# A change to a kernel

A Trainium2 kernel in Tile. Each change is traced through the code before it is run; then its result is given, and at the end why.

## The inputs

The reference program's inputs, by name, type and shape:

~~~text
x: float32 [16, 1024, 128]
adj: int32 [16, 1024, 1024]
L0_gnn_kernel_1: float32 [128, 256]
L0_gnn_bias_1: float32 [256]
L0_gnn_gamma_1: float32 [256]
L0_gnn_beta_1: float32 [256]
L0_gnn_kernel_2: float32 [256, 128]
L0_gnn_bias_2: float32 [128]
L0_gnn_gamma_2: float32 [128]
L0_gnn_beta_2: float32 [128]
L1_gnn_W: float32 [128, 128]
L1_gnn_a: float32 [256]
L2_gnn_a_0: float32 [128, 1]
L2_gnn_a_1: float32 [128, 1]
L2_gnn_a_2: float32 [128, 1]
L2_gnn_a_3: float32 [128, 1]
L3_gnn_W: float32 [128, 128]
L3_gnn_a: float32 [256, 1]
~~~

## The kernel

This version passes the check below. Parts that the changes do not touch are left out, as marked.

~~~python
from contextlib import ExitStack
import concourse.bass as bass
import concourse.tile as tile
from concourse import mybir
from concourse.masks import make_identity
from concourse._compat import with_exitstack
F32 = mybir.dt.float32
F32R = mybir.dt.float32r
BF16 = mybir.dt.bfloat16
I32 = mybir.dt.int32
U16 = mybir.dt.uint16
F16 = mybir.dt.float16
AF = mybir.ActivationFunctionType
ALU = mybir.AluOpType
AX = mybir.AxisListType
PSUM = bass.MemoryType.PSUM
P = 128
NEG = -(2.0**100)
MASKED = -(2.0**98)
LOWEST = -3.0e38
FAR = 2.0**100
OPEN = 2.0**98
HIGHEST = 3.0e38
# ... lines 24 to 29 stand in the diff
def gnn_stack(ctx: ExitStack, tc: tile.TileContext, x, adj, k1, b1, g1, be1, k2, b2, g2, be2,
              w1, a1, e0, e1, e2, e3, w3, a3, out):
    nc = tc.nc
    B, N, D = x.shape
    NB = N // P
    C0 = k1.shape[1]
    CB = C0 // P
    HW = 512
    NH = N // HW
    HB = HW // P
    WX = D + 1
    WG = HW // WX
    const = ctx.enter_context(tc.tile_pool(name="const", bufs=1))
    banks = ExitStack()
    big = [banks.enter_context(tc.tile_pool(name="big_w", bufs=2, space=PSUM))]
    def ps_big(name):
        return big[0].tile([P, N], F32, tag="big", name=name)
    def ps_small(name):
        return ps_big(name)[:, :HW]
    ident = const.tile([P, P], F32, name="ident")
    make_identity(nc, ident)
    ident_h = const.tile([P, P], F16, name="ident_h")
    nc.vector.tensor_copy(ident_h, ident)
    ones = const.tile([P, P], F32, name="ones")
    nc.vector.memset(ones, 1.0)
    mhalf = const.tile([P, NB], F32, name="mhalf")
    nc.vector.memset(mhalf, -0.5)
    bn2 = const.tile([P, 2], F32, name="bn2")
# ... lines 58 to 63 stand in the diff
        nc.tensor.transpose(t[:, :P], src, ident)
        dst = pool.tile([P, P], F32, name=name)
        nc.vector.tensor_copy(dst, t[:, :P])
        return dst
    def people_weights(sp, tag=""):
        k1_sb = sp.tile([P, C0], F32, name=f"k1_sb{tag}")
        nc.scalar.dma_start(k1_sb, k1)
        k2_sb = sp.tile([P, CB, P], F32, name=f"k2_sb{tag}")
        nc.scalar.dma_start(k2_sb, k2.rearrange("(cb c) o -> c cb o", c=P))
        cols1 = sp.tile([P, 3, CB], F32, name=f"cols1{tag}")
        for n, v in enumerate((b1, g1, be1)):
            nc.scalar.dma_start(cols1[:, n, :], v.rearrange("(cb c) -> c cb", c=P))
        cols2 = sp.tile([P, 3], F32, name=f"cols2{tag}")
        for n, v in enumerate((b2, g2, be2)):
            nc.scalar.dma_start(cols2[:, n : n + 1], v.rearrange("(c o) -> c o", o=1))
        k1t = [transposed(sp, k1_sb[:, cb * P : (cb + 1) * P], f"k1t{cb}{tag}") for cb in range(CB)]
        st1 = sp.tile([P, CB, B * NH, 6], F32, name=f"st1{tag}")
        return k1_sb, k2_sb, k1t, cols1, cols2, st1
    stat = ExitStack()
    sp = stat.enter_context(tc.tile_pool(name="stat", bufs=1))
    first = people_weights(sp)
    k1_sb, st1 = first[0], first[5]
    w1_sb = sp.tile([P, P], F32, name="w1_sb")
    nc.scalar.dma_start(w1_sb, w1)
    w3_sb = sp.tile([P, P], F32, name="w3_sb")
    nc.scalar.dma_start(w3_sb, w3)
    a1_sb = sp.tile([P, 2], F32, name="a1_sb")
    nc.scalar.dma_start(a1_sb, a1.rearrange("(t o) -> o t", o=P))
    a3_sb = sp.tile([P, 2], F32, name="a3_sb")
    nc.scalar.dma_start(a3_sb, a3.rearrange("(t o) u -> o (t u)", o=P))
    edge = const.tile([P, 4], F32, name="edge")
    for n, v in enumerate((e0, e1, e2, e3)):
        nc.scalar.dma_start(edge[:, n : n + 1], v)
    edge_n = const.tile([P, 1], F32, name="edge_n")
    nc.vector.tensor_scalar_mul(edge_n, edge[:, 0:1], -1.0)
    w1t = transposed(sp, w1_sb, "w1t")
    w3t = transposed(sp, w3_sb, "w3t")
    def score_weights(w_in_out, w_out_in, a_sb, name):
        t = ps_small(f"{name}_ps")
        nc.tensor.matmul(t[:, 0:2], w_out_in, a_sb, start=True, stop=True)
        ext = const.tile([P, WX], F32, name=f"{name}_x")
        nc.vector.tensor_copy(ext[:, :P], w_in_out)
        nc.vector.tensor_copy(ext[:, P : P + 1], t[:, 0:1])
        cols = const.tile([P, 1], F32, name=f"{name}_c")
# ... lines 108 to 123 stand in the diff
        for n in range(NB):
            nc.vector.bn_stats(st[:, n, :], xs[:, n, :])
        for n in range(NB):
            nc.vector.bn_aggr(mv[:, n, :], st[:, n, :])
        va = pool.tile([P, NB], F32, tag="ln_va", name=f"va_{tagged}")
        nc.gpsimd.tensor_scalar_add(va, mv[:, :, 1], LN_EPS)
        rstd = pool.tile([P, NB], F32, tag="ln_rs", name=f"rs_{tagged}")
        nc.gpsimd.tensor_tensor(rstd, va, mhalf, ALU.pow)
        sh = pool.tile([P, NB], F32, tag="ln_sh", name=f"sh_{tagged}")
        nc.vector.scalar_tensor_tensor(sh, mv[:, :, 0], -1.0, rstd, ALU.mult, ALU.mult)
        return rstd, sh
    banks.close()
    with tc.tile_pool(name="bank", bufs=2, space=PSUM) as bank, \
            tc.tile_pool(name="pair", bufs=3, space=PSUM) as pair, tc.tile_pool(name="pf", bufs=2) as pf, tc.tile_pool(name="pf_a", bufs=4 * NB) as pf_a, \
            tc.tile_pool(name="pf_t", bufs=2 * NB) as pf_t:
        def rows_of(t):
            return t.rearrange("p (k d) -> p k d", d=D)
        def ps_bank(name, dtype=F32, cols=HW):
            return bank.tile([P, cols], dtype, tag="bank", name=name)
        def in_halves(dst, src, w):
            hi, lo = dst[:, :, :w], dst[:, :, w : 2 * w]
            nc.scalar.activation(hi, src, AF.Copy, scale=1.0 / LEFT)
            nc.vector.scalar_tensor_tensor(lo, hi, -LEFT, src, ALU.mult, ALU.add)
# ... lines 147 to 149 left out
        def bring(b, res):
            res["x"] = pf.tile([P, N], F32, tag="xb", bufs=3, name=f"xb{b}")
            nc.sync.dma_start(rows_of(res["x"]), x[b].rearrange("(k p) d -> p k d", p=P))
            res["a"] = []
            for j in range(NB):
                a = pf_a.tile([P, N], F16, tag="a", name=f"a{b}_{j}")
                nc.gpsimd.dma_start(a, adj[b, j * P : (j + 1) * P, :])
                res["a"].append(a)
        def load(b, res, behind):
            xb = res["x"]
            x3 = rows_of(xb)
            with tc.issue_after(behind) if behind else ExitStack():
                rstd, sh = normed(x3, pf, f"a{b}")
            for n in range(NB):
                nc.scalar.activation(x3[:, n, :], x3[:, n, :], AF.Identity, bias=sh[:, n : n + 1],
                                     scale=rstd[:, n : n + 1])
            nc.vector.tensor_scalar(xb, xb, 0.0, LEFT, ALU.max, ALU.mult)
            hx = pf.tile([P, NB, 2 * D + 1], F16, tag="hx", name=f"hx{b}")
            in_halves(hx, x3, D)
            nc.gpsimd.memset(hx[:, :, 2 * D :], 1.0)
            res["h"] = hx
        def turned(b, res):
            deg = pf.tile([P, NB], F32, tag="deg", name=f"deg{b}")
            res["at"] = []
            for i in range(NB):
                t = ps_bank(f"at{b}_{i}", F16, N)
                for j in range(NB):
                    nc.tensor.transpose(t[:, j * P : (j + 1) * P],
                                        res["a"][j][:, i * P : (i + 1) * P], ident_h)
# ... lines 179 to 184 stand in the diff
            res["deg"], res["rdeg"] = deg, rdeg
        def product(acc, left, n, right):
            for m in range(NB):
                nc.tensor.matmul(acc, left[m][:, n * P : (n + 1) * P], right[:, m, :],
                                 start=(m == 0), stop=(m == NB - 1))
        def first_product(b, res):
            r = pf.tile([P, NB, D], F32, tag="r", name=f"r{b}")
            count = pf.tile([P, NB], F32, tag="count", name=f"count{b}")
            for c in range(0, NB, 2):
                t = pair.tile([P, 2, HW], F32, tag="pair", name=f"racc{b}_{c}")
                for k in range(2):
                    product(t[:, k, : 2 * D + 1], res["a"], c + k, res["h"])
                last = joined(r[:, c : c + 2], t, D)
                nc.vector.tensor_tensor(count[:, c : c + 2], res["deg"][:, c : c + 2], t[:, :, 2 * D],
                                        ALU.subtract)
            res["last"] = last
            many = pf.tile([P, NB], F32, tag="many", name=f"many{b}")
            nc.vector.tensor_scalar(many, res["deg"], N + 0.5, None, ALU.is_gt)
            nc.vector.scalar_tensor_tensor(odd[:, b * NB : (b + 1) * NB], count, 0.5, many, ALU.is_gt, ALU.max)
            nc.vector.tensor_tensor(r, r, res["rdeg"].unsqueeze(2).to_broadcast([P, NB, D]), ALU.mult)
            res["r"] = r
            rd = pf.tile([P, NB], F32, tag="rd", name=f"rd{b}")
            nc.vector.tensor_scalar_mul(rd, res["rdeg"], LEFT * UP)
            rr = pf.tile([P, NB, WX], F32, tag="rr", bufs=1, name=f"rr{b}")
            nc.vector.tensor_tensor(rr[:, :, :D], r, rd.unsqueeze(2).to_broadcast([P, NB, D]), ALU.mult)
            nc.vector.tensor_copy(rr[:, :, D], rd)
            rx = pf.tile([P, NB, 2 * WX], F16, tag="rx", name=f"rx{b}")
            in_halves(rx, rr, WX)
            res["rx"] = rx
        def rows_turned(dst, src, name, scale=1.0):
            for hf in range(NH):
                t = ps_bank(f"{name}_{hf}")
                for k in range(HB):
                    nc.tensor.transpose(t[:, k * P : (k + 1) * P], src[:, hf * HB + k, :D], ident)
                nc.scalar.activation(dst[:, hf * HW : (hf + 1) * HW], t, AF.Copy, scale=scale)
        def second_products(b, res):
            rs = pf.tile([P, N], F32, tag="rs", name=f"rs{b}")
            rows_turned(rs, res["r"], f"rn{b}")
            g = pf.tile([P, NB, WX], F32, tag="g", name=f"g{b}")
            for i in range(0, NB, 2):
                t = pair.tile([P, 2, HW], F32, tag="pair", name=f"gacc{b}_{i}")
                for k in range(2):
                    product(t[:, k, : 2 * WX], res["at"], i + k, res["rx"])
                joined(g[:, i : i + 2], t, WX)
            for cb in range(CB):
                for hf in range(NH):
                    t = ps_bank(f"reg{b}_{cb}_{hf}")
# ... lines 232 to 237 stand in the diff
            t = ps_bank(f"qt{b}")
            nc.tensor.transpose(t[:NB, :P], g[:, :, D], ident)
            qt = pf.tile([NB, P], F32, tag="qt", name=f"qt{b}")
            nc.scalar.activation(qt, t[:NB, :P], AF.Copy, scale=1.0 / UP)
            nc.scalar.dma_start(q_all[b : b + 1, :].rearrange("o (k c) -> o k c", c=P), qt)
        state = [{} for _ in range(B)]
# ... lines 244 to 246 left out
        for b in range(B + 1):
            if b + 2 < B:
                bring(b + 2, state[b + 2])
            if b < B:
                turned(b, state[b])
                first_product(b, state[b])
            if b + 1 < B:
                load(b + 1, state[b + 1], state[b]["last"])
            if b:
# ... lines 256 to 270 stand in the diff
            def rstd_of(var, n, name):
                v = pn.tile([P, n], F32, name=f"{name}_v")
                nc.gpsimd.tensor_scalar_add(v, var, BN_EPS)
                rs = pn.tile([P, n], F32, name=f"{name}_r")
                nc.gpsimd.tensor_tensor(rs, v, mhalf[:, :n], ALU.pow)
# ... lines 276 to 280 left out
            nc.vector.tensor_tensor(mean1, mv1[:, :, 0], cols1[:, 0, :], ALU.add)
            s1 = pn.tile([P, CB], F32, name="s1")
            nc.vector.tensor_tensor(s1, rstd_of(mv1[:, :, 1], CB, "bn1"), cols1[:, 1, :], ALU.mult)
            v1 = pn.tile([P, CB], F32, name="v1")
            nc.vector.tensor_tensor(v1, cols1[:, 0, :], mean1, ALU.subtract)
            nc.vector.tensor_tensor(v1, v1, s1, ALU.mult)
            nc.vector.tensor_tensor(v1, v1, cols1[:, 2, :], ALU.add)
            kc_ps, u_ps = ps_small("kc_ps"), ps_small("u_ps")
# ... lines 289 to 317 left out
            nc.vector.tensor_tensor(bn2[:, 0:1], rstd_of(mv2[:, 1:2], 1, "bn2"), cols2[:, 1:2], ALU.mult)
# ... lines 319 to 322 left out
    def general():
        xg = [arm.enter_context(tc.tile_pool(name=f"keep{b}", bufs=1)).tile([P, N], F32, name=f"xg{b}")
              for b in range(B)]
        stat = ExitStack()
        sp = stat.enter_context(tc.tile_pool(name="stat_g", bufs=1))
        weights = people_weights(sp, "_g")
        k1_sb, st1 = weights[0], weights[5]
        def norm_relu(xs, pool, tagged, h_bufs=2):
# ... lines 331 to 343 left out
            for n in range(NB):
                nc.scalar.activation(h[:, n, :], xs[:, n, :], AF.Relu,
                                     bias=sh[:, n : n + 1], scale=rstd[:, n : n + 1])
            return h
        qt = sp.tile([NB, B, P], F32, name="qt")
        with tc.tile_pool(name="pa", bufs=2) as pa, tc.tile_pool(name="pa_rows", bufs=10) as rows:
            def load(b):
                xb = pa.tile([P, NB, D], F32, tag="xb", name=f"xb{b}")
# ... lines 352 to 354 left out
                    a = rows.tile([P, N], I32, tag="adj", name=f"adj{b}_{j}")
# ... lines 356 to 365 left out
            for b in range(B):
# ... lines 367 to 371 left out
                for i in range(NB):
# ... lines 373 to 381 left out
                    rc = pa.tile([P, 1], F32, tag="rc", bufs=4, name=f"rc{b}_{i}")
                    nc.vector.reciprocal(rc, cs)
                    rv = pa.tile([P, 1], F32, tag="rv", bufs=4, name=f"rv{b}_{i}")
# ... lines 385 to 432 left out
        pb = arm.enter_context(tc.tile_pool(name="pb", bufs=2))
        rows = arm.enter_context(tc.tile_pool(name="pb_rows", bufs=2))
        code_p = arm.enter_context(tc.tile_pool(name="code", bufs=2 * NB))
        def attend(b, layer, values, score, finish):
            sums = pb.tile([P, NB], F32, tag="sums", name=f"sums{b}_{layer}")
            tops = pb.tile([P, NB], F32, tag="tops", name=f"tops{b}_{layer}")
            pts = {}
            def turn(n, p):
                hf, k = divmod(n, HB)
                if k == 0:
                    pts[hf] = pb.tile([P, NB, HW], F32, tag="pt", name=f"pt{b}_{layer}_{hf}")
                t = ps_big(f"ptp{b}_{layer}_{n}")
                for m in range(NB):
                    nc.tensor.transpose(t[:, m * P : (m + 1) * P], p[:, m * P : (m + 1) * P], ident)
                nc.scalar.copy(pts[hf][:, :, k * P : (k + 1) * P], t.rearrange("p (m n) -> p m n", n=P))
            def gather(hf):
                acc = ps_small(f"acc{b}_{layer}_{hf}")
                for m in range(NB):
                    nc.tensor.matmul(acc, values[:, m, :], pts[hf][:, m, :],
                                     start=(m == 0), stop=(m == NB - 1))
                ot = pb.tile([P, HW], F32, tag="ot", name=f"ot{b}_{layer}_{hf}")
                nc.scalar.copy(ot, acc)
                t = ps_small(f"on{b}_{layer}_{hf}")
                for k in range(HB):
                    nc.tensor.transpose(t[:, k * P : (k + 1) * P], ot[:, k * P : (k + 1) * P], ident)
                sl = slice(hf * HB, (hf + 1) * HB)
                rc = pb.tile([P, HB], F32, tag="rc", name=f"rc{b}_{layer}_{hf}")
                nc.vector.reciprocal(rc, sums[:, sl])
                finish(hf, t.rearrange("p (k d) -> p k d", d=D), rc, tops[:, sl])
            last = None
            for n in range(NB + 1):
                if n < NB:
                    p, nm = score(n, tops[:, n : n + 1], f"{b}_{layer}_{n}")
                    nc.scalar.activation(p, p, AF.Exp, bias=nm, accum_out=sums[:, n : n + 1])
                if n > 1 and (n - 1) % HB == 0:
                    gather((n - 1) // HB - 1)
                if last is not None:
                    turn(*last)
                last = (n, p)
                yield
            gather(NH - 1)
            yield
# ... lines 475 to 478 left out
            ht = pb.tile([P, N], F32, tag="ht", bufs=3, name=f"ht{tagged}")
# ... lines 480 to 490 left out
        def gat(b, layer, xs, codes, weights, masked, finish):
            w, wdst = weights
            h = norm_relu(xs, pb, f"{b}_{layer}", 3)
            ht = transposed_rows(h, f"{b}_{layer}")
            wh = pb.tile([P, NB, D], F32, tag="h", bufs=3, name=f"wh{b}_{layer}")
            src = pb.tile([P, NB], F32, tag="src", name=f"src{b}_{layer}")
            n = 0
            while n < NB:
                t = ps_big(f"whp{b}_{layer}_{n}").rearrange("p (g c) -> p g c", c=HW)
                for g in range(NH):
                    k = min(WG, NB - n)
                    for m in range(k):
                        nc.tensor.matmul(t[:, g, m * WX : (m + 1) * WX],
                                         ht[:, (n + m) * P : (n + m + 1) * P], w, start=True, stop=True)
                    if k:
                        tk = t[:, g, : k * WX].rearrange("p (m c) -> p m c", c=WX)
                        nc.scalar.copy(wh[:, n : n + k, :], tk[:, :, :D])
                        nc.vector.tensor_copy(src[:, n : n + k], tk[:, :, D])
                    n += k
            t = ps_big(f"dstp{b}_{layer}")
            for hf in range(NH):
                nc.tensor.matmul(t[:, hf * HW : (hf + 1) * HW], wdst, ht[:, hf * HW : (hf + 1) * HW],
                                 start=True, stop=True)
            dst = pb.tile([P, N], F32, tag="ht", bufs=3, name=f"dst{b}_{layer}")
            nc.scalar.copy(dst, t)
            def score(n, top, tagged):
                mb = rows.tile([P, N], BF16, tag="mb", name=f"mb{tagged}")
                nc.vector.tensor_scalar(mb, codes(n), 0.0, NEG, masked, ALU.mult)
                z = rows.tile([P, N], F32, tag="z", bufs=4, name=f"z{tagged}")
                nc.vector.tensor_tensor_reduce(z, dst, mb, 1.0, LOWEST, ALU.add, ALU.max, accum_out=top)
                ny = pb.tile([P, 1], F32, tag="ny", bufs=8, name=f"ny{tagged}")
                nc.vector.tensor_scalar(ny, top, -1.0, src[:, n : n + 1], ALU.mult, ALU.subtract)
                nc.scalar.activation(z, z, AF.Identity, bias=src[:, n : n + 1])
                nc.vector.scalar_tensor_tensor(z, z, SLOPE, z, ALU.mult, ALU.max)
                return z, neg_leaky(ny, tagged)
            yield from attend(b, layer, wh, score, finish)
        def add_people(b):
            xb = rows.tile([P, N], F32, tag="z", bufs=4, name=f"xc{b}")
# ... lines 529 to 535 left out
        def layers(b):
            add_people(b)
            xs = xg[b].rearrange("p (k d) -> p k d", d=D)
# ... lines 539 to 541 left out
                    a = rows.tile([P, N], I32, tag="adj", name=f"ad{b}_{n}")
# ... lines 543 to 546 left out
            def finish1(hf, o, rc, top):
                rv = pb.tile([P, HB], F32, tag="rv", name=f"rv{b}_{hf}")
                nc.vector.scalar_tensor_tensor(rv, top, MASKED, rc, ALU.is_gt, ALU.mult)
                for k in range(HB):
                    n = hf * HB + k
                    nc.vector.scalar_tensor_tensor(xs[:, n, :], o[:, k, :], rv[:, k : k + 1], xs[:, n, :],
                                                   ALU.mult, ALU.add)
            yield from gat(b, 1, xs, codes, gat1, ALU.is_equal, finish1)
            h = norm_relu(xs, pb, f"{b}_2", 3)
            ht = transposed_rows(h, f"{b}_2")
            def score2(n, top, tagged):
                c = codes(n)
                hk = pb.tile([P, 4, P], F32, tag="hk", name=f"hk{tagged}")
                for k in range(4):
                    nc.scalar.activation(hk[:, k, :], ht[:, n * P : (n + 1) * P], AF.Copy,
                                         scale=edge[:, k : k + 1])
# ... lines 563 to 581 left out
            def finish2(hf, o, rc, top):
                for k in range(HB):
                    n = hf * HB + k
                    nc.vector.scalar_tensor_tensor(xs[:, n, :], o[:, k, :], rc[:, k : k + 1], xs[:, n, :],
                                                   ALU.mult, ALU.add)
            yield from attend(b, 2, h, score2, finish2)
            def finish3(hf, o, rc, top):
                y = pb.tile([P, HB, D], F32, tag="y", name=f"y{b}_{hf}")
                for k in range(HB):
                    nc.vector.tensor_scalar_mul(y[:, k, :], o[:, k, :], rc[:, k : k + 1])
                m = pb.tile([P, HB, D], F32, tag="m", name=f"m{b}_{hf}")
                nc.vector.tensor_scalar_min(m, y, 0.0)
                nc.scalar.activation(m, m, AF.Exp)
                xh = xs[:, hf * HB : (hf + 1) * HB, :]
                nc.vector.scalar_tensor_tensor(m, m, -1.0, xh, ALU.add, ALU.add)
                nc.vector.scalar_tensor_tensor(xh, y, 0.0, m, ALU.max, ALU.add)
                nc.sync.dma_start(
                    out[b, hf * HW : (hf + 1) * HW, :].rearrange("(k p) d -> p k d", p=P), xh)
            yield from gat(b, 3, xs, codes, gat3, ALU.is_le, finish3)
        behind = 6
        running, b = [], 0
        while running or b < B:
            if b < B and len(running) < 2 and (not running or running[0][1] > behind):
                running.append([layers(b), 0])
                b += 1
            for r in list(running):
                r[1] += 1
                if next(r[0], r) is r:
                    running.remove(r)
    def spread_pair(b, u, pool):
        ub = pool.tile([B, P], F32, tag="ub", name=f"ub{b}")
        nc.vector.tensor_scalar_mul(ub, u[:B], ident[:B, b : b + 1])
        return ub, lambda hf: q_all[:, hf * HW : (hf + 1) * HW]
# ... lines 615 to 617 left out
        return g
    def people_of(b, pool):
        return pool.tile([P, N], F32, tag="people", name=f"people{b}")
    def done(b, people):
        nc.scalar.dma_start(people_far[b], people)
# ... lines 623 to 636 stand in the diff
    HW = 512
# ... lines 638 to 659 stand in the diff
        def norm(b, layer, xs, res):
            tg = f"{b}_{layer}"
            st = pc.tile([P, NB, 6], F32, tag="ln_st", bufs=3, name=f"st{tg}")
            mv = pc.tile([P, NB, 2], F32, tag="ln_mv", bufs=3, name=f"mv{tg}")
            for n in range(NB):
                nc.vector.bn_stats(st[:, n, :], xs[:, n, :])
            for n in range(NB):
                nc.vector.bn_aggr(mv[:, n, :], st[:, n, :])
            va = pc.tile([P, NB], F32, tag="ln_va", name=f"va{tg}")
            nc.gpsimd.tensor_scalar_add(va, mv[:, :, 1], LN_EPS)
            rstd = pc.tile([P, NB], F32, tag="ln_rs", name=f"rs{tg}")
            nc.gpsimd.tensor_tensor(rstd, va, mhalf, ALU.pow)
# ... lines 672 to 678 stand in the diff
            yield
# ... lines 680 to 689 stand in the diff
            pts = {}
# ... lines 691 to 697 stand in the diff
                evacuated(n, pts[hf][:, :, k * P : (k + 1) * P], t.rearrange("p (m n) -> p m n", n=P))
            def gather(hf):
                acc = ps_small(f"acc{b}_{layer}_{hf}")
# ... lines 701 to 707 stand in the diff
                    nc.tensor.transpose(t[:, k * P : (k + 1) * P], ot[:, k * P : (k + 1) * P], ident)
# ... lines 709 to 715 stand in the diff
                    y, low = score(n, lows[:, n : n + 1], f"{b}_{layer}_{n}")
                    nc.scalar.activation(y, y, AF.Exp, bias=low, scale=-1.0,
                                         accum_out=sums[:, n : n + 1])
                if n > 1 and (n - 1) % HB == 0:
                    gather((n - 1) // HB - 1)
                if last is not None:
                    turn(*last)
                last = (n, y)
# ... lines 724 to 773 stand in the diff
            t = ps_big(f"x1_{b}")
            for n in range(NB):
                nc.tensor.transpose(t[:, n * P : (n + 1) * P], xg[:, n * P : (n + 1) * P], ident)
# ... lines 777 to 827 stand in the diff
                nc.vector.scalar_tensor_tensor(m, m, -1.0, xh, ALU.add, ALU.add)
# ... lines 829 to 845 stand in the diff
def kernel(**inputs):
    import numpy as _np
    import concourse.bacc as _bacc
    import concourse.tile as _tile
    from concourse import mybir as _mybir
    from concourse.bass_utils import run_bass_kernel_spmd as _run
    nc = _bacc.Bacc("TRN2", target_bir_lowering=False, num_devices=1)
    arrays, args = {}, []
    for name in _INS:
        a = _np.ascontiguousarray(inputs[name])
        arrays[f"in_{name}_dram"] = a
        args.append(nc.dram_tensor(f"in_{name}_dram", a.shape, _mybir.dt.from_np(a.dtype), kind="ExternalInput").ap())
    shape = inputs['x'].shape
    args.append(nc.dram_tensor("out_0_dram", shape, _mybir.dt.float32, kind="ExternalOutput").ap())
# ... lines 860 to 863 left out
~~~

## The check

Each version is built for the chip and then run in the instruction-level simulator with its race detector on. The run must end, and the outputs must be finite and agree with the reference within bounds. A version can fail by a data race, a semaphore race, a deadlock, NaN or inf, wrong values, a read of memory that it has not written, or a refusal by the build. The simulator fills memory that was never written with NaN and refuses most reads of bytes that still belong to an earlier tile. Tile gives a tile its slot at its first write; tiles of one tag take their slots in the order in which the code first writes them, while other ready work may be reordered; a deadlock over slots is found when the kernel is built.

## Change 1, to the kernel above

~~~diff
--- before.py
+++ after.py
@@ -24,6 +24,8 @@
 SLOPE = 0.2
 LEFT = 2.0**11
 UP = 2.0**10
+MOST = 31.0
+WIDEST = 10.0
 LN_EPS = 1e-5
 BN_EPS = 1e-3
 @with_exitstack
@@ -58,6 +60,7 @@
     flag = const.tile([1, 1], I32, name="flag")
     far = ctx.enter_context(tc.tile_pool(name="far", bufs=1, space=bass.MemoryType.DRAM))
     g_far = [far.tile([P, N], F32, name=f"g_far{b}") for b in range(B)]
+    at_far = [far.tile([NB, P, N], F16, name=f"at_far{b}") for b in range(B)]
     people_far = [far.tile([P, N], F32, name=f"people_far{b}") for b in range(B)]
     def transposed(pool, src, name):
         t = ps_small(f"{name}_ps")
@@ -108,16 +111,25 @@
         nc.vector.tensor_copy(cols, t[:, 1:2])
         wide = const.tile([P, P], F32, name=f"{name}_w")
         nc.vector.tensor_scalar_mul(wide, ones, cols)
-        ext_n = const.tile([P, WX], F32, name=f"{name}_xn")
-        nc.vector.tensor_copy(ext_n[:, :P], w_in_out)
-        nc.vector.tensor_scalar_mul(ext_n[:, P : P + 1], t[:, 0:1], -1.0)
-        wide_n = const.tile([P, P], F32, name=f"{name}_wn")
-        nc.vector.tensor_scalar_mul(wide_n, wide, -1.0)
-        return (ext, wide), (ext_n, wide_n)
-    gat1, gat1_n = score_weights(w1t, w1_sb, a1_sb, "gat1")
-    gat3, gat3_n = score_weights(w3_sb, w3t, a3_sb, "gat3")
+        ext_p = const.tile([P, WX + 1], F32, name=f"{name}_xp")
+        nc.vector.tensor_copy(ext_p[:, :P], w_in_out)
+        nc.vector.tensor_scalar_mul(ext_p[:, P : P + 1], t[:, 1:2], -1.0)
+        nc.vector.tensor_copy(ext_p[:, P + 1 : P + 2], t[:, 0:1])
+        wide_p = const.tile([P, P], F32, name=f"{name}_wp")
+        nc.vector.tensor_scalar_mul(wide_p, ones, ext_p[:, P + 1 : P + 2])
+        sq = sp.tile([P, P], F32, name=f"{name}_sq")
+        nc.vector.tensor_tensor(sq, w_in_out, w_in_out, ALU.mult)
+        t = ps_small(f"{name}_norm")
+        nc.tensor.matmul(t[:, :P], ones, sq, start=True, stop=True)
+        norm = sp.tile([P, 1], F32, name=f"{name}_n")
+        nc.vector.tensor_reduce(norm, t[:, :P], AX.X, ALU.max)
+        return (ext, wide), (ext_p, wide_p), norm
+    gat1, gat1_p, norm1 = score_weights(w1t, w1_sb, a1_sb, "gat1")
+    gat3, gat3_p, norm3 = score_weights(w3_sb, w3t, a3_sb, "gat3")
     q_all = sp.tile([B, N], F32, name="q_all")
-    odd = sp.tile([P, B * NB], F32, name="odd")
+    odd = sp.tile([P, 2 * B * NB + 2], F32, name="odd")
+    for n, norm in enumerate((norm1, norm3)):
+        nc.vector.tensor_scalar(odd[:, 2 * B * NB + n : 2 * B * NB + n + 1], norm, MOST**2 / D, None, ALU.is_gt)
     def normed(xs, pool, tagged):
         st = pool.tile([P, NB, 6], F32, tag="ln_st", name=f"st_{tagged}")
         mv = pool.tile([P, NB, 2], F32, tag="ln_mv", name=f"mv_{tagged}")
@@ -179,6 +191,7 @@
                 at = pf_t.tile([P, N], F16, tag="at", name=f"att{b}_{i}")
                 nc.scalar.activation(at, t, AF.Square, accum_out=deg[:, i : i + 1])
                 res["at"].append(at)
+                nc.sync.dma_start(at_far[b][i], at)
             rdeg = pf.tile([P, NB], F32, tag="rdeg", name=f"rdeg{b}")
             nc.vector.tensor_scalar_max(rdeg, deg, 0.5)
             nc.vector.reciprocal(rdeg, rdeg)
@@ -232,6 +245,8 @@
                     nc.tensor.matmul(t, k1_sb[:, cb * P : (cb + 1) * P],
                                      rs[:, hf * HW : (hf + 1) * HW], start=True, stop=True)
                     nc.vector.bn_stats(st1[:, cb, b * NH + hf, :], t)
+            o = (B + b) * NB
+            nc.vector.tensor_scalar(odd[:, o : o + NB], g[:, :, D], 0.5, None, ALU.is_lt)
             gt = pf.tile([P, N], F32, tag="gt", name=f"gt{b}")
             rows_turned(gt, g, f"gt{b}", 1.0 / UP)
             nc.scalar.dma_start(g_far[b], gt)
@@ -256,15 +271,13 @@
                 second_products(b - 1, state[b - 1])
                 state[b - 1].clear()
     big[0] = banks.enter_context(tc.tile_pool(name="big", bufs=4, space=PSUM))
+    odd_p = sp.tile([P, 1], F32, name="odd_p")
+    nc.vector.tensor_reduce(odd_p, odd, AX.X, ALU.max)
     t = ps_small("odd_ps")
-    nc.tensor.transpose(t[:, :P], odd, ident)
-    odd_t = sp.tile([P, 1], F32, name="odd_t")
-    nc.vector.tensor_reduce(odd_t, t[:, :P], AX.X, ALU.max)
-    t = ps_small("odd_ps1")
-    nc.tensor.transpose(t[:1, :P], odd_t, ident)
+    nc.tensor.transpose(t[:1, :P], odd_p, ident)
     odd_1 = sp.tile([1, 1], F32, name="odd_1")
     nc.vector.tensor_reduce(odd_1, t[:1, :P], AX.X, ALU.max)
-    nc.vector.tensor_scalar(flag, odd_1, 0.5, None, ALU.is_gt)
+    nc.vector.tensor_copy(flag, odd_1)
     def second(weights, spread, fetch, people_of, done):
         k1_sb, k2_sb, k1t, cols1, cols2, st1 = weights
         with tc.tile_pool(name="pn", bufs=1) as pn, tc.tile_pool(name="pn_x", bufs=3) as pnx:
@@ -623,14 +636,13 @@
     second(first, spread_pair, fetch, people_of, done)
     stat.close()
     banks.close()
-    any_type = nc.values_load(flag[:1, :1], min_val=0, max_val=1)
-    with tc.If(any_type == 0) as both:
-        plain_layers(tc, people_far, x, adj, out, ident, mhalf, bn2, edge_n, gat1_n, gat3_n)
-    with both.Else():
+    with tc.If(nc.values_load(flag[:1, :1], min_val=0, max_val=1) == 0):
+        plain_layers(tc, people_far, at_far, x, adj, out, ident, mhalf, bn2, edge_n, gat1_p, gat3_p, flag)
+    with tc.If(nc.values_load(flag[:1, :1], min_val=0, max_val=1) == 1):
         with ExitStack() as arm:
             big[0] = arm.enter_context(tc.tile_pool(name="big_g", bufs=4, space=PSUM))
             general()
-def plain_layers(tc, people_far, x, adj, out, ident, mhalf, bn2, edge_n, gat1, gat3):
+def plain_layers(tc, people_far, at_far, x, adj, out, ident, mhalf, bn2, edge_n, gat1, gat3, flag):
     nc = tc.nc
     B, N, D = x.shape
     NB = N // P
@@ -638,22 +650,28 @@
     NH = N // HW
     HB = HW // P
     WX = D + 1
-    WG = HW // WX
+    WS = D + 2
+    WG = HW // WS
     with ExitStack() as ctx:
-        big = ctx.enter_context(tc.tile_pool(name="big_p", bufs=3, space=PSUM))
-        small = ctx.enter_context(tc.tile_pool(name="small_p", bufs=2, space=PSUM))
+        big = ctx.enter_context(tc.tile_pool(name="big_p", bufs=4, space=PSUM))
+        small = ctx.enter_context(tc.tile_pool(name="small_p", bufs=0, space=PSUM)) if 0 else None
         pc = ctx.enter_context(tc.tile_pool(name="pc", bufs=2))
-        mask_p = ctx.enter_context(tc.tile_pool(name="mask", bufs=3 * NB))
+        wide_at = pc.tile([1, 2 * B], F32, bufs=1, name="wide_at")
+        coef = pc.tile([2, 2], F32, bufs=1, name="coef")
+        nc.vector.memset(coef, -1.0)
+        nc.vector.tensor_tensor(coef[:, 0:1], ident[:2, 0:1], ident[:2, 0:1], ALU.mult)
+        one2 = pc.tile([2, P], F32, bufs=1, name="one2")
+        nc.vector.memset(one2, 1.0)
         def ps_big(name):
             return big.tile([P, N], F32, tag="big", name=name)
         def ps_small(name):
-            return small.tile([P, HW], F32, tag="small", name=name)
+            return small.tile([P, HW], F32, tag="small", name=name) if small else ps_big(name)[:, :HW]
         def y_tile(name):
-            return pc.tile([P, N], F32, tag="y", bufs=6, name=name)
+            return pc.tile([P, NB * WS], F32, tag="y", bufs=5, name=name)
         def rows_of(t):
             return t.rearrange("p (k d) -> p k d", d=D)
         def evacuated(n, dst, src):
-            if n % 3 == 2:
+            if n % 3 == 2 and False:
                 nc.vector.tensor_copy(dst, src)
             else:
                 nc.scalar.copy(dst, src)
@@ -672,7 +690,7 @@
             sh = pc.tile([P, NB], F32, tag="ln_sh", name=f"sh{tg}")
             nc.vector.scalar_tensor_tensor(sh, mv[:, :, 0], -1.0, rstd, ALU.mult, ALU.mult)
             yield
-            h = pc.tile([P, NB, D], F32, tag="h", bufs=6, name=f"h{tg}")
+            h = pc.tile([P, NB, D], F32, tag="h", bufs=3, name=f"h{tg}")
             for n in range(NB):
                 nc.scalar.activation(h[:, n, :], xs[:, n, :], AF.Relu,
                                      bias=sh[:, n : n + 1], scale=rstd[:, n : n + 1])
@@ -680,10 +698,118 @@
             t = ps_big(f"htp{tg}")
             for n in range(NB):
                 nc.tensor.transpose(t[:, n * P : (n + 1) * P], h[:, n, :], ident)
-            ht = pc.tile([P, N], F32, tag="ht", bufs=6, name=f"ht{tg}")
+            ht = pc.tile([P, N], F32, tag="ht", bufs=3, name=f"ht{tg}")
             nc.scalar.copy(ht, t)
             res["h"], res["ht"] = h, ht
             yield
+        def gat(b, layer, xs, weights, finish):
+            w, wsrc = weights
+            tg = f"{b}_{layer}"
+            res = {}
+            mt = [pc.tile([P, N], F16, tag="mt", bufs=16, name=f"mt{tg}_{j}") for j in range(NB)]
+            for j in range(NB):
+                nc.sync.dma_start(mt[j], at_far[b][j])
+            yield from norm(b, layer, xs, res)
+            ht = res["ht"]
+            wx = pc.tile([P, NB, WS], F32, tag="wx", name=f"wx{tg}")
+            n = 0
+            while n < NB:
+                t = ps_big(f"whp{tg}_{n}").rearrange("p (g c) -> p g c", c=HW)
+                for g in range(NH):
+                    k = min(WG, NB - n)
+                    for m in range(k):
+                        nc.tensor.matmul(t[:, g, m * WS : (m + 1) * WS],
+                                         ht[:, (n + m) * P : (n + m + 1) * P], w, start=True, stop=True)
+                    if k:
+                        nc.scalar.copy(wx[:, n : n + k, :], t[:, g, : k * WS].rearrange("p (m c) -> p m c", c=WS))
+                    n += k
+            nt, s = wx[:, :, D], wx[:, :, WX]
+            yield
+            t = ps_big(f"srp{tg}")
+            for hf in range(NH):
+                nc.tensor.matmul(t[:, hf * HW : (hf + 1) * HW], wsrc, ht[:, hf * HW : (hf + 1) * HW],
+                                 start=True, stop=True)
+            sr = pc.tile([P, N], F32, tag="sr", bufs=1, name=f"sr{tg}")
+            nc.scalar.copy(sr, t)
+            ends = pc.tile([P, 2], F32, tag="ends", name=f"ends{tg}")
+            nc.vector.tensor_reduce(ends[:, 0:1], nt, AX.X, ALU.min)
+            nc.vector.tensor_reduce(ends[:, 1:2], nt, AX.X, ALU.max, negate=True)
+            t = ps_small(f"endp{tg}")
+            nc.tensor.transpose(t[:2, :P], ends, ident)
+            end = pc.tile([2, 1], F32, tag="end", name=f"end{tg}")
+            nc.vector.tensor_reduce(end, t[:2, :P], AX.X, ALU.min)
+            end2 = pc.tile([2, 2], F32, tag="end2", name=f"end2{tg}")
+            nc.vector.tensor_scalar_mul(end2, coef, end)
+            nc.tensor.matmul(t[:, P : P + 2], one2, end2, start=True, stop=True)
+            top = pc.tile([P, 2], F32, tag="top", name=f"top{tg}")
+            nc.vector.tensor_copy(top, t[:, P : P + 2])
+            i = 2 * b + layer // 2
+            nc.vector.tensor_scalar(wide_at[:, i : i + 1], top[:1, 1:2], WIDEST, None, ALU.is_gt)
+            slope_top = pc.tile([P, 1], F32, tag="stop", name=f"stop{tg}")
+            nc.vector.tensor_scalar_mul(slope_top, top[:, 0:1], SLOPE)
+            uv = pc.tile([P, 2, NB], F32, tag="uv", name=f"uv{tg}")
+            nc.scalar.activation(uv[:, 0, :], nt, AF.Exp, bias=top[:, 0:1], scale=-1.0)
+            nc.scalar.activation(uv[:, 1, :], nt, AF.Exp, bias=slope_top, scale=-SLOPE)
+            nc.vector.tensor_scalar_mul(uv, uv, LEFT * LEFT)
+            z = pc.tile([P, NB], F32, tag="z", name=f"z{tg}")
+            nc.vector.tensor_scalar(z, s, top[:, 0:1], None, ALU.subtract)
+            zl = pc.tile([P, NB], F32, tag="zl", name=f"zl{tg}")
+            nc.vector.scalar_tensor_tensor(zl, z, SLOPE, z, ALU.mult, ALU.max)
+            row = pc.tile([P, 2, NB], F32, tag="row", name=f"row{tg}")
+            nc.vector.tensor_tensor(row[:, 0, :], z, zl, ALU.subtract)
+            nc.vector.scalar_tensor_tensor(row[:, 1, :], z, SLOPE, zl, ALU.mult, ALU.subtract)
+            nc.scalar.activation(row, row, AF.Exp)
+            yield
+            pieces = []
+            for n in range(2):
+                f = y_tile(f"f{tg}_{n}")[:, : NB * WX].rearrange("p (k c) -> p k c", c=WX)
+                if False:
+                    for k in range(NB):
+                        nc.scalar.mul(f[:, k, :D], wx[:, k, :D], uv[:, n, k : k + 1])
+                else:
+                    nc.vector.tensor_tensor(f[:, :, :D], wx[:, :, :D],
+                                            uv[:, n, :].unsqueeze(2).to_broadcast([P, NB, D]), ALU.mult)
+                nc.vector.tensor_copy(f[:, :, D], uv[:, n, :])
+                px = pc.tile([P, NB, 2 * WX], F16, tag="px", bufs=3, name=f"px{tg}_{n}")
+                nc.scalar.activation(px[:, :, :WX], f, AF.Copy, scale=1.0 / LEFT)
+                nc.vector.scalar_tensor_tensor(px[:, :, WX:], px[:, :, :WX], -LEFT, f, ALU.mult, ALU.add)
+                pieces.append(px)
+                yield
+            for hf in range(NH):
+                cols = slice(hf * HW, (hf + 1) * HW)
+                parts = [[], []]
+                for j in range(NB):
+                    up = pc.tile([P, HW], F16, tag="up", bufs=16, name=f"up{tg}_{hf}_{j}")
+                    if 0 and j % 0 == 0:
+                        sg = pc.tile([P, HW], U16, tag="sg", bufs=3, name=f"sg{tg}_{hf}_{j}")
+                        pass
+                    nc.vector.scalar_tensor_tensor(up, sr[:, cols], nt[:, j : j + 1], mt[j][:, cols],
+                                                   ALU.is_gt, ALU.mult)
+                    down = pc.tile([P, HW], F16, tag="down", bufs=16, name=f"down{tg}_{hf}_{j}")
+                    (nc.gpsimd if 0 and j % 0 == 1 else nc.vector).tensor_tensor(down, mt[j][:, cols], up, ALU.subtract)
+                    parts[0].append(up)
+                    parts[1].append(down)
+                    if j % 2:
+                        yield
+                yy = y_tile(f"yy{tg}_{hf}")[:, : HB * 2 * WX].rearrange("p (k c) -> p k c", c=2 * WX)
+                for k in range(HB):
+                    i = hf * HB + k
+                    t = ps_big(f"av{tg}_{i}").rearrange("p (n c) -> p n c", c=HW)
+                    for n in range(2):
+                        for j in range(NB):
+                            nc.tensor.matmul(t[:, n, : 2 * WX], parts[n][j][:, k * P : (k + 1) * P], pieces[n][:, j, :],
+                                             start=(j == 0), stop=(j == NB - 1))
+                    nc.scalar.mul(yy[:, k, :], t[:, 0, : 2 * WX], row[:, 0, i : i + 1])
+                    nc.vector.scalar_tensor_tensor(yy[:, k, :], t[:, 1, : 2 * WX], row[:, 1, i : i + 1], yy[:, k, :],
+                                                   ALU.mult, ALU.add)
+                    if k % 2:
+                        yield
+                o = pc.tile([P, HB, WX], F32, tag="o", bufs=2, name=f"o{tg}_{hf}")
+                nc.vector.scalar_tensor_tensor(o, yy[:, :, WX:], 1.0 / LEFT, yy[:, :, :WX], ALU.mult, ALU.add)
+                rc = pc.tile([P, HB], F32, tag="rc", name=f"rc{tg}_{hf}")
+                nc.vector.reciprocal(rc, o[:, :, D])
+                finish(hf, o, rc)
+                yield
         def attend(b, layer, values, score, finish):
             sums = pc.tile([P, NB], F32, tag="sums", name=f"sums{b}_{layer}")
             lows = pc.tile([P, NB], F32, tag="lows", name=f"lows{b}_{layer}")
@@ -691,7 +817,7 @@
             def turn(n, p):
                 hf, k = divmod(n, HB)
                 if k == 0:
-                    pts[hf] = pc.tile([P, NB, HW], F32, tag="pt", bufs=3, name=f"pt{b}_{layer}_{hf}")
+                    pts[hf] = pc.tile([P, NB, HW], F32, tag="pt", bufs=2, name=f"pt{b}_{layer}_{hf}")
                 t = ps_big(f"ptp{b}_{layer}_{n}")
                 for m in range(NB):
                     nc.tensor.transpose(t[:, m * P : (m + 1) * P], p[:, m * P : (m + 1) * P], ident)
@@ -701,7 +827,7 @@
                 for m in range(NB):
                     nc.tensor.matmul(acc, values[:, m, :], pts[hf][:, m, :],
                                      start=(m == 0), stop=(m == NB - 1))
-                ot = pc.tile([P, HW], F32, tag="ot", bufs=4, name=f"ot{b}_{layer}_{hf}")
+                ot = pc.tile([P, HW], F32, tag="ot", bufs=3, name=f"ot{b}_{layer}_{hf}")
                 nc.scalar.copy(ot, acc)
                 t = ps_small(f"on{b}_{layer}_{hf}")
                 for k in range(HB):
@@ -709,7 +835,7 @@
                 sl = slice(hf * HB, (hf + 1) * HB)
                 rc = pc.tile([P, HB], F32, tag="rc", name=f"rc{b}_{layer}_{hf}")
                 nc.vector.reciprocal(rc, sums[:, sl])
-                finish(hf, rows_of(t), rc, lows[:, sl])
+                finish(hf, rows_of(t), rc)
             last = None
             for n in range(NB + 1):
                 if n < NB:
@@ -724,50 +850,10 @@
                 yield
             gather(NH - 1)
             yield
-        def gat(b, layer, xs, masks, weights, finish):
-            w, wdst = weights
-            tg = f"{b}_{layer}"
-            res = {}
-            yield from norm(b, layer, xs, res)
-            ht = res["ht"]
-            wh = pc.tile([P, NB, D], F32, tag="h", bufs=6, name=f"wh{tg}")
-            src = pc.tile([P, NB], F32, tag="src", name=f"src{tg}")
-            n = 0
-            while n < NB:
-                t = ps_big(f"whp{tg}_{n}").rearrange("p (g c) -> p g c", c=HW)
-                for g in range(NH):
-                    k = min(WG, NB - n)
-                    for m in range(k):
-                        nc.tensor.matmul(t[:, g, m * WX : (m + 1) * WX],
-                                         ht[:, (n + m) * P : (n + m + 1) * P], w, start=True, stop=True)
-                    if k:
-                        tk = t[:, g, : k * WX].rearrange("p (m c) -> p m c", c=WX)
-                        nc.scalar.copy(wh[:, n : n + k, :], tk[:, :, :D])
-                        nc.vector.tensor_copy(src[:, n : n + k], tk[:, :, D])
-                    n += k
-            src2 = pc.tile([P, NB], F32, tag="src2", name=f"src2{tg}")
-            nc.vector.tensor_scalar_mul(src2, src, SLOPE)
-            yield
-            t = ps_big(f"dstp{tg}")
-            for hf in range(NH):
-                nc.tensor.matmul(t[:, hf * HW : (hf + 1) * HW], wdst, ht[:, hf * HW : (hf + 1) * HW],
-                                 start=True, stop=True)
-            dst = pc.tile([P, N], F32, tag="ht", bufs=6, name=f"dst{tg}")
-            nc.scalar.copy(dst, t)
-            yield
-            def score(n, low, tagged):
-                w2 = y_tile(f"w{tagged}")
-                nc.scalar.activation(w2, dst, AF.Identity, bias=src2[:, n : n + 1], scale=SLOPE)
-                y = y_tile(f"y{tagged}")
-                nc.vector.scalar_tensor_tensor(y, dst, src[:, n : n + 1], w2, ALU.add, ALU.min)
-                nc.vector.tensor_tensor_reduce(y, y, masks(n), 1.0, HIGHEST, ALU.add, ALU.min,
-                                               accum_out=low)
-                return y, low
-            yield from attend(b, layer, wh, score, finish)
         def layers(b):
-            xb = y_tile(f"xc{b}")
+            xb = y_tile(f"xc{b}")[:, :N]
             nc.sync.dma_start(rows_of(xb), x[b].rearrange("(k p) d -> p k d", p=P))
-            xg = pc.tile([P, N], F32, tag="xg", bufs=4, name=f"xg{b}")
+            xg = pc.tile([P, N], F32, tag="xg", bufs=3, name=f"xg{b}")
             nc.sync.dma_start(xg, people_far[b])
             nc.vector.tensor_scalar(xg, xg, bn2[:, 0:1], bn2[:, 1:2], ALU.mult, ALU.add)
             yield
@@ -777,51 +863,39 @@
             nc.vector.tensor_tensor(xg, t, xb, ALU.add)
             yield
             xs = rows_of(xg)
-            mask = {}
-            def masks(n):
-                if n not in mask:
-                    a = pc.tile([P, N], I32, tag="adj", name=f"ad{b}_{n}")
-                    nc.sync.dma_start(a, adj[b, n * P : (n + 1) * P, :])
-                    mask[n] = mask_p.tile([P, N], BF16, tag="mask", name=f"mask{b}_{n}")
-                    nc.vector.tensor_scalar(mask[n], a, 0.0, FAR, ALU.is_equal, ALU.mult)
-                return mask[n]
-            def finish1(hf, o, rc, low):
-                rv = pc.tile([P, HB], F32, tag="rv", name=f"rv{b}_{hf}")
-                nc.vector.scalar_tensor_tensor(rv, low, OPEN, rc, ALU.is_lt, ALU.mult)
+            def added(hf, o, rc):
                 for k in range(HB):
                     n = hf * HB + k
-                    nc.vector.scalar_tensor_tensor(xs[:, n, :], o[:, k, :], rv[:, k : k + 1],
+                    nc.vector.scalar_tensor_tensor(xs[:, n, :], o[:, k, :D], rc[:, k : k + 1],
                                                    xs[:, n, :], ALU.mult, ALU.add)
-            yield from gat(b, 1, xs, masks, gat1, finish1)
+            yield from gat(b, 1, xs, gat1, added)
             res = {}
             yield from norm(b, 2, xs, res)
             h, ht = res["h"], res["ht"]
-            hk = pc.tile([P, N], F32, tag="ht", bufs=6, name=f"hk{b}")
+            hk = pc.tile([P, N], F32, tag="ht", bufs=3, name=f"hk{b}")
             nc.vector.tensor_scalar_mul(hk, ht, edge_n)
             yield
             def score2(n, low, tagged):
+                a = pc.tile([P, N], BF16, tag="adj", bufs=2, name=f"ad{tagged}")
+                nc.gpsimd.dma_start(a, adj[b, n * P : (n + 1) * P, :])
+                mask = pc.tile([P, N], BF16, tag="mask", bufs=3, name=f"mask{tagged}")
+                nc.vector.tensor_scalar(mask, a, 0.0, FAR, ALU.is_equal, ALU.mult)
                 t = ps_big(f"ek{tagged}")
                 for hf in range(NH):
                     nc.tensor.matmul(t[:, hf * HW : (hf + 1) * HW], hk[:, n * P : (n + 1) * P],
                                      ht[:, hf * HW : (hf + 1) * HW], start=True, stop=True)
-                y = y_tile(f"z{tagged}")
-                nc.vector.tensor_tensor_reduce(y, t, mask[n], 1.0, HIGHEST, ALU.add, ALU.min,
-                                               accum_out=low)
+                y = y_tile(f"z{tagged}")[:, :N]
+                nc.vector.tensor_tensor_reduce(y, t, mask, 1.0, HIGHEST, ALU.add, ALU.min, accum_out=low)
                 nc.vector.scalar_tensor_tensor(y, y, SLOPE, y, ALU.mult, ALU.min)
                 nm = pc.tile([P, 1], F32, tag="nm", bufs=8, name=f"nm{tagged}")
                 nc.vector.scalar_tensor_tensor(nm, low, SLOPE, low, ALU.mult, ALU.min)
                 return y, nm
-            def finish2(hf, o, rc, low):
+            yield from attend(b, 2, h, score2, added)
+            def finish3(hf, o, rc):
+                y = pc.tile([P, HB, D], F32, tag="ot", bufs=3, name=f"y{b}_{hf}")
                 for k in range(HB):
-                    n = hf * HB + k
-                    nc.vector.scalar_tensor_tensor(xs[:, n, :], o[:, k, :], rc[:, k : k + 1],
-                                                   xs[:, n, :], ALU.mult, ALU.add)
-            yield from attend(b, 2, h, score2, finish2)
-            def finish3(hf, o, rc, low):
-                y = pc.tile([P, HB, D], F32, tag="ot", bufs=4, name=f"y{b}_{hf}")
-                for k in range(HB):
-                    nc.vector.tensor_scalar_mul(y[:, k, :], o[:, k, :], rc[:, k : k + 1])
-                m = pc.tile([P, HB, D], F32, tag="ot", bufs=4, name=f"m{b}_{hf}")
+                    nc.vector.tensor_scalar_mul(y[:, k, :], o[:, k, :D], rc[:, k : k + 1])
+                m = pc.tile([P, HB, D], F32, tag="ot", bufs=3, name=f"m{b}_{hf}")
                 nc.vector.tensor_scalar_min(m, y, 0.0)
                 nc.scalar.activation(m, m, AF.Exp)
                 xh = xs[:, hf * HB : (hf + 1) * HB, :]
@@ -829,17 +903,19 @@
                 nc.vector.scalar_tensor_tensor(xh, y, 0.0, m, ALU.max, ALU.add)
                 nc.sync.dma_start(
                     out[b, hf * HW : (hf + 1) * HW, :].rearrange("(k p) d -> p k d", p=P), xh)
-            yield from gat(b, 3, xs, masks, gat3, finish3)
-        behind = 8
+            yield from gat(b, 3, xs, gat3, finish3)
         running, b = [], 0
         while running or b < B:
-            if b < B and len(running) < 3 and (not running or running[-1][1] > behind):
+            if b < B and len(running) < 2 and (not running or running[-1][1] > 8):
                 running.append([layers(b), 0])
                 b += 1
             for r in list(running):
                 r[1] += 1
                 if next(r[0], r) is r:
                     running.remove(r)
+        wide = pc.tile([1, 1], F32, bufs=1, name="wide")
+        nc.vector.tensor_reduce(wide, wide_at, AX.X, ALU.max)
+        nc.vector.tensor_copy(flag, wide)
 _INS = ['x', 'adj', 'L0_gnn_kernel_1', 'L0_gnn_bias_1', 'L0_gnn_gamma_1', 'L0_gnn_beta_1',
         'L0_gnn_kernel_2', 'L0_gnn_bias_2', 'L0_gnn_gamma_2', 'L0_gnn_beta_2', 'L1_gnn_W', 'L1_gnn_a',
         'L2_gnn_a_0', 'L2_gnn_a_1', 'L2_gnn_a_2', 'L2_gnn_a_3', 'L3_gnn_W', 'L3_gnn_a']
~~~

### Trace

1. Hunks in order.
- Constants `MOST`, `WIDEST`; DRAM tiles `at_far[b]` [NB, P, N] F16.
- `score_weights`: new `ext_p` [P,130], `wide_p`, `sq`, `norm`, and a second tag-"big" PSUM tile.
- `odd` widens to `2*B*NB+2`; its last two columns come from `norm`.
- `turned` stores `at` to `at_far`; `second_products` fills `odd[:, (B+b)*NB:]`.
- Flag: free-axis max, one transpose, `tensor_copy` to I32.
- If/Else becomes two `tc.If`, each loading `flag`.
- `plain_layers`: `big_p` bufs 4, no small pool, new `wide_at`, `coef`, `one2`, wider `y` with bufs 5; `h`, `ht`, `xg`, `ot` to 3, `pt` to 2.
- New `gat` with tags `mt`, `wx`, `sr`, `px`, `up`, `down`, `o`.
- Masks move into `score2`; two batches run, not three; `flag` is rewritten at the end.

2. Sizes. D = 128. The old `transpose(t[:, :P], odd, ident)` needed B*NB = 128. The old `big_p` (3 tiles of [P,N] F32) plus two small banks fits 8 banks at N = 1024. So NB = 8, B = 16, NH = 2, HB = 4, WS = 130, WG = 3. The new `big_p` takes 4×2 = 8 banks, all of PSUM. `big` is closed by `banks.close()` before it.

3. SBUF of `pc`, KiB per partition: y 5×4160 B = 20.3; h 12; ht 12; mt 32; wx 2×4160 B = 8.1; sr 4; px 3×4128 B = 12.1; up 16; down 16; o 4; pt 32; ot 6; xg 12; adj 4; mask 6; small tiles about 2.5. The sum is about 199. `const` adds ident, ones, four `ext` and four `wide` tiles, about 5.6. The total is about 204.6. The Trainium skill, "SBUF — State Buffer", gives 224 KiB less 16 KiB of scratch, about 208 KiB.
In bytes: 20800+12288+12288+32768+8320+4096+12384+16384+16384+4160+32768+6144+12288+4096+6144 = 201312. Small tags (ln_st 576, ln_mv 192, about 20 more tags) add about 2700. `const` adds about 5800. The total is near 209800, about 3 KiB under the limit. It fits narrowly.

4. Written before read?
- `odd`: columns 0..127 come from `first_product`, 128..255 from `second_products` (b = 0..15), and 256, 257 from the norms. All 258 are written before `odd_p`.
- `at_far[b][i]` is written for every i, and `mt[j]` reads it later as a DRAM tile.
- `wide_at` index `2*b + layer//2` gives 2b for layer 1 and 2b+1 for layer 3, covering all 32.
- `wx`: groups k = 3, 3, then 2, 0 cover 8 blocks; 3×130 = 390 ≤ 512.
- `yy` takes 4×258 = 1032 ≤ 1040 columns, and `f` takes 8×129 = 1032.

5. PSUM groups. `av` puts n = 0 and n = 1 in separate banks, each 258 wide with its own start. ScalarE reads bank 0 and VectorE bank 1. In `endp` the transpose writes columns 0..127 and the `one2` matmul writes 128..129 with `start=True`, after `end` was read. Only `yy` is a second input to the VectorE op, and it lies in SBUF.

6. Values. `ext_p` column 128 is −dst and column 129 is src, so nt = −t. `end` = (min nt, −max nt). `coef` = [[1,−1],[0,−1]]. So top0 = min nt = −max t, and top1 = max nt − min nt, the range. uv0 = exp(t − tmax) and uv1 = exp(0.2(t − tmax)). z = s + tmax, and the rows are exp(z − leaky z) and exp(0.2z − leaky z). `up` = (s_i > −t_j)·mask, which selects the positive side. The algebra matches a softmax of leaky(s+t). The high half holds uv·2^22/2^11 ≤ 2048 times |Wh| ≤ MOST = 31, which is 63488 < 65504. The low half, joined at 1/LEFT, restores f/LEFT. An empty row sets `odd` through `g[:, :, D] < 0.5`. Layer 3 loads its `mt` from the same `at_far`; the old plain path also passed the same `masks` to both layers.

7. Slots within one batch. `mt` uses 8 of 16, `up` and `down` 8 per half, `px` 2 of 3. In `gat`, `f` dies at its `px` and `yy` at `o`. In layer 2, `ht` and `hk` hold 2 slots of tag "ht", and `h` lives through `attend`. `finish3` holds y and m of "ot". One batch alone fits.

8. Two batches: yields counted. Opening 2. `gat`: norm 3, 1, 1, 2, then per half 4+2+1, total 21 (steps 3–23). Norm 2 is steps 24–26, `hk` 27, `attend` 10 (28–37), gat 3 steps 38–58. B starts once A has count 9, so B's step is A's minus 9. C starts when A is removed at its step 59, with B at 50; C then trails B by 50, and D trails C by 9.

9. Single-slot `sr`. A writes it at step 7. Its last read is in half 1, steps 17–20. B writes its `sr` at B step 7, which is A step 16, before A's remaining reads are traced. B's copy waits for A's reads of step 20. Can those reads proceed? They need `up` slots. Tiles of one tag are first written in code order, so the question is whether B writes an `up` ahead of A's last one. B's first `up` is at B step 10 = A step 19. In round 19, A writes j = 4, 5 of half 1, then B writes up j = 0, 1. In round 20, A writes j = 6, 7.

10. Following that order. B's `up0` reads B's `sr`. B's `sr` needs the one slot (`bufs=1`), released only after A's last read, which is the instruction that writes A's `up` (hf 1, j = 7). A's `up` j = 6 and 7 stand after B's `up0` and `up1` in the write order of tag "up". So A's up6 waits on B's up0, B's up0 waits on B's `sr`, and B's `sr` waits on A's up6 and up7. The cycle closes.

11. Does it depend on the exact count? Lines of `norm` and `layers` ahead of `gat` shift both batches equally; only the lag matters. The lag: A appended, count 1 after round 1, `> 8` true after round 9, so B's step 1 falls in round 10, a lag of 9. Relative to the `sr` step s, `px` takes s+1 and s+2, half 0 ups s+3..s+6, matmuls s+7, s+8, finish s+9, half 1 ups s+10..s+13. B's first up is at s+3+9 = s+12 < s+13. The overlap holds, with one round to spare. Correction to step 9: `sr` and `row` share step 7, so s = 7 and the numbers 19 and 20 stand.

12. Remaining places. `px` has the same pattern: A's two tiles live to step 22 and B's second waits, but A needs no later `px` to free them. The casting DMAs are on `nc.gpsimd`, as the Trainium skill, "DMA: Bandwidth & Descriptors", requires. The second `values_load` follows the first If, which rewrites `flag`. The Trainium skill does not say how register loads are ordered against that write.

13. Weighing. The `sr`/`up` cycle follows from printed lines and the tag order, and would be found at build. SBUF is about 3 KiB short of full and could refuse first if padding is larger than counted. The `flag` ordering would only be met at run time. The forecast is a slot deadlock at the first pair of batches in layer 1.

Verdict before the run: it deadlocks (chance of passing: 24 in 100).

### Result

The version deadlocked.

~~~text
DeadlockException: Deadlock detected!
Tile mask0_2_3_7290 (needed by I-7291, InstTensorScalarPtr from kernel.py::882) is waiting for a slot of tag 'mask' of pool 'pc' (bufs=3); all of that tag's slots are held by mask0_2_0_7175, mask0_2_1_7196, mask0_2_2_7228.
Tile ad0_2_5_7380 (needed by I-7381, InstDMACopy from kernel.py::880) is waiting for a slot of tag 'adj' of pool 'pc' (bufs=2); all of that tag's slots are held by ad0_2_3_7288, ad0_2_4_7349.
Tile xg3_8657 (needed by I-8658, InstDMACopy from kernel.py::857) is waiting for a slot of tag 'xg' of pool 'pc' (bufs=3); all of that tag's slots are held by xg0_6494, xg1_6635, xg2_8392.
Tile mt0_3_6_7571 (needed by I-7579, InstDMACopy from kernel.py::711) is waiting for a slot of tag 'mt' of pool 'pc' (bufs=16); all of that tag's slots are held by mt0_1_6_6513, mt0_1_7_6514, mt0_3_0_7565, mt0_3_1_7566, mt0_3_2_7567, mt0_3_3_7568, mt0_3_4_7569, mt0_3_5_7570, mt1_1_0_6664, mt1_1_1_6665, mt1_1_2_6666, mt1_1_3_6667, mt1_1_4_6668, mt1_1_5_6669, mt1_1_6_6670, mt1_1_7_6671.
Tile sr1_1_6834 (needed by I-6835, InstTensorCopy from kernel.py::733) is waiting for a slot of tag 'sr' of pool 'pc' (bufs=1); all of that tag's slots are held by sr0_1_6584.
Tile av0_1_7_6989 (needed by I-6990, InstMatmult from kernel.py::800) is waiting for a slot of tag 'big' of pool 'big_p' (bufs=4); all of that tag's slots are held by av0_1_4_6924, av0_1_5_6943, av0_1_6_6970, srp1_1_6831.
Tile px1_1_1_6888 (needed by I-6889, InstActivation from kernel.py::774) is waiting for a slot of tag 'px' of pool 'pc' (bufs=3); all of that tag's slots are held by px0_1_0_6616, px0_1_1_6622, px1_1_0_6874.
If the tiles on a line above must be live at the same time, raise bufs= for their tag or give some of them another tag.
  line 936, in kernel: with _tile.TileContext(nc) as tc:
~~~

## Trying a fix

Step 10 found this fault: `sr1_1` waits for `sr0_1` under `bufs=1`, so `srp1_1` stays beside `av0_1_4` to `av0_1_6`, and `av0_1_7` waits. A second `sr` is needed; `xg` can pay for it, since only two batches run.

~~~diff
--- before.py
+++ after.py
@@ -730,5 +730,5 @@
                 nc.tensor.matmul(t[:, hf * HW : (hf + 1) * HW], wsrc, ht[:, hf * HW : (hf + 1) * HW],
                                  start=True, stop=True)
-            sr = pc.tile([P, N], F32, tag="sr", bufs=1, name=f"sr{tg}")
+            sr = pc.tile([P, N], F32, tag="sr", bufs=2, name=f"sr{tg}")
             nc.scalar.copy(sr, t)
             ends = pc.tile([P, 2], F32, tag="ends", name=f"ends{tg}")
@@ -854,5 +854,5 @@
             xb = y_tile(f"xc{b}")[:, :N]
             nc.sync.dma_start(rows_of(xb), x[b].rearrange("(k p) d -> p k d", p=P))
-            xg = pc.tile([P, N], F32, tag="xg", bufs=3, name=f"xg{b}")
+            xg = pc.tile([P, N], F32, tag="xg", bufs=2, name=f"xg{b}")
             nc.sync.dma_start(xg, people_far[b])
             nc.vector.tensor_scalar(xg, xg, bn2[:, 0:1], bn2[:, 1:2], ALU.mult, ALU.add)
~~~

With two `sr` slots, the second batch's first `up` no longer waits for the first batch's last. The spare `xg` slot pays the 4096 bytes, so the `pc` total is unchanged; a third batch starts only after the first is removed. `px` still peaks at four wanted against three slots, but the matmuls that free it need nothing behind the waiting tile. The reload of `flag` and the numerics remain untested risks. Chance of passing: 77 in 100.

The patched version passed the check.

The run confirms that a second `sr` slot cures the build's deadlock with two batches in flight; the passed version was not run on a chip. The `xg` cut adds nothing to that cure beyond the 4096 bytes it pays. It gives up a third slot that could let a third batch's load overlap the first batch's output. No run tested either hunk alone. `px` needed no mending.

## Why change 1 failed

The deciding rule comes from the check's description: tiles of one tag are first written in code order. An `up` slot may be free and batch 0's late tiles still wait, because batch 1's first `up` stands before them and cannot be written without its `sr`.

Before the change no such pair existed. The plain path had no `up` tag, and its counterpart of `sr`, the tile `dst`, drew on tag "ht" with `bufs=6`.

The exception came while Tile built the kernel.

On a chip. The build stops while the instructions are being ordered, so no program exists and nothing reaches a chip.

The trace in hindsight. Step 10 decided it, on the counts of steps 8 and 9, which hold. Step 11 is false in "with one round to spare": the margin is zero, since at lag 10 batch 0's j = 6, 7 are traced first in the same round. Step 12 rightly saw that the `px` wait closes no cycle: three slots stayed and the patched version passed. In step 3 the 201312 bytes add up, and no space refusal came in either run. The `flag` doubt of step 12 produced no failure in the patched version, whose `values_load` lines are unchanged, though the result does not show which arm ran. Step 6's empty-row claim rests on `joined`, which is left out.

To carry over. When generators interleave batches and a tag has fewer slots than the batches in flight need at once, number the rounds of the older tile's last read and of the newer tile's first reader; within one round the order in which the batches are traced decides. If both readers make the first writes of tiles of one tag, the newer batch's comes first in code order, and no other slot of the older tile's tag comes free, the slot never frees.
